# A change to a kernel

A Trainium2 kernel in raw Bass. Each change is traced through the code before it is run; then its result is given, and at the end why.

## The inputs

The reference program's inputs, by name, type and shape:

~~~text
L0_attn_x: float32 [8, 512, 128]
L0_attn_W_in: float32 [4, 128, 776]
L0_attn_conv_w: float32 [4, 512, 4]
L0_attn_conv_b: float32 [4, 512]
L0_attn_dt_bias: float32 [4, 8]
L0_attn_A_log: float32 [4, 8]
L0_attn_D: float32 [4, 8]
L0_attn_gate_norm_w: float32 [4, 256]
L0_attn_W_out: float32 [4, 256, 128]
L0_attn_block_norm_w: float32 [4, 128]
L0_attn_final_norm_w: float32 [128]
L0_ffn_norm_weight: float32 [128]
L0_ffn_router_w: float32 [8, 128]
L0_ffn_sw1: float32 [128, 512]
L0_ffn_sb1: float32 [512]
L0_ffn_sw2: float32 [512, 128]
L0_ffn_sb2: float32 [128]
L0_ffn_ew1: float32 [8, 128, 512]
L0_ffn_eb1: float32 [8, 512]
L0_ffn_ew2: float32 [8, 512, 128]
L0_ffn_eb2: float32 [8, 128]
L0_c: float32 [8, 128]
L0_wmod: float32 [128, 768]
~~~

## The kernel

This version passes the check below. Parts that the changes do not touch are left out, as marked.

~~~python
import concourse.bass as bass
from concourse import mybir
from contextlib import ExitStack
F32 = mybir.dt.float32
BF16 = mybir.dt.bfloat16
F32R = mybir.dt.float32r
ACT = mybir.ActivationFunctionType
ALU = mybir.AluOpType
AX = mybir.AxisListType
P = 128
NB, L, DM = 8, 512, 128
NL, DI, NH, HD, DS = 4, 256, 8, 32, 128
CH = 128
NC = L // CH
NE, HE = 8, 512
STEPS = NL * NB
EXPLN = "natural_log_exp_and_others"
C_WDT, C_BNW, C_CW, C_CB, C_DTB, C_NA, C_D, C_GW = 0, 32, 33, 49, 53, 54, 55, 57
NPAR = 60
NX = NE + 1
HT = HE // P
F_B1, F_B2, F_NW, F_FW, F_RW = 0, NX * HT, NX * HT + NX, NX * HT + NX + 1, NX * HT + NX + 2
NPAR2 = F_RW + NE
K_ID, K_ONE, K_MASK, K_SEL, K_SELX = 0, 128, 256, 768, 1792
K_SELD, K_M1, K_M2, K_EPS5, K_EPS8, K_TRI = 2048, 2080, 2081, 2082, 2083, 2084
NCST = K_TRI + 64
W_COL = [DI, DI + P, 2 * DI, 2 * DI + DS, 0, P]
SILU_TURN = [2, 3, 0, 1, 4, 5]
X0, X1, TB, TC = 0, 1, 2, 3
def wait(eng, sem, value):
    if isinstance(value, int) and value <= 0:
        return
    eng.wait_ge(sem, value)
def build(nc, x, w_in, w_out, par, cst, c_t, wmod, par2, w1, w2, out):
    ctx = ExitStack()
    with ctx:
        scope = [ctx]
        def sb(name, cols, dt=F32, parts=P):
            return scope[0].enter_context(nc.sbuf_tensor(name, [parts, cols], dt))
        def sem(name):
            return ctx.enter_context(nc.semaphore(name))
        bank = [ctx.enter_context(nc.psum_tensor(f"bank{i}", [P, 512], F32)) for i in range(8)]
        h = sb("h", NB * L)
        xT = sb("xT", NB * L)
        PAR = sb("PAR", NL * NPAR)
        CST = sb("CST", NCST)
        MOD = sb("MOD", 48)
# ... lines 48 to 55 left out
        ones_row = sb("ones_row", P)
        PAR2 = sb("PAR2", NPAR2)
        RAW = [sb(f"RAW{w}", NX * HE) for w in range(2)]
        scope[0] = ExitStack()
        WA = [sb(f"WA{t}", P) for t in range(6)]
        WDT = sb("WDT", 32)
        WO_raw, WO = sb("WO_raw", 2 * DM), sb("WO", 2 * DM)
        sqh, lnm, rB, hn = sb("sqh", L), sb("lnm", L), sb("rB", L), sb("hn", L)
        cv = [sb(f"cv{t}", L) for t in range(4)]
# ... lines 65 to 75 left out
        E = [sb(f"E{g}", 512) for g in range(2)]
        M = [sb(f"M{g}", 512) for g in range(2)]
        S = [None] + [sb(f"S{c}", DI) for c in range(1, NC)]
# ... lines 79 to 87 left out
        xn = sb("xn", 2 * L)
        cT, cS, wm = sb("cT", NB), sb("cS", NB), sb("wm", 6 * DM)
        gsg = sb("gsg", 16)
        scope[0].close()
        scope[0] = ctx
        WH = [sb(f"WH{w}", NX * HE, F32R) for w in range(2)]
        WL = [sb(f"WL{w}", NX * HE, F32R) for w in range(2)]
        nH, nL = sb("nH", 2 * L, F32R), sb("nL", 2 * L, F32R)
        hr = [RAW[0][:, t * L:(t + 1) * L] for t in range(HT)]
        hH = [sb(f"hH{t}", L, F32R) for t in range(HT)]
        hL = [sb(f"hL{t}", L, F32R) for t in range(HT)]
        sqf, lnf, rf, nT = sb("sqf", L), sb("lnf", L), sb("rf", L), sb("nT", L)
        pr, prx, rnk, pm, cmb, cr = [sb(n, 32) for n in ("pr", "prx", "rnk", "pm", "cmb", "cr")]
        cgt, ceq = sb("cgt", 256), sb("ceq", 256)
        csum = sb("csum", 4)
        C3 = sb("C3", P, BF16)
        CT = sb("CT", L, BF16, parts=32)
        eb, ec, acc, fo, ob = [RAW[1][:, t * L:(t + 1) * L] for t in range(5)]
        gaf = sb("gaf", NB)
        s_cst, s_x, s_par, s_mod = sem("cst_in"), sem("x_in"), sem("par_in"), sem("mod_in")
        const_v, const_p = sem("const_v"), sem("const_p")
        bn_v, rstd_a, xn_v, xt_mm, xt_ev = sem("bn_v"), sem("rstd_a"), sem("xn_v"), sem("xt_mm"), sem("xt_ev")
        cs_a, mod_mm, mod_v = sem("cs_a"), sem("mod_mm"), sem("mod_v")
        wa = [sem(f"wa{t}") for t in range(6)]
        s_wo, p4_in = sem("wo_in"), sem("p4_in")
        wdt_a, hup, sqh_a, ms_mm, rb_a, hn_v = sem("wdt_a"), sem("hup"), sem("sqh_a"), sem("ms_mm"), sem("rb_a"), sem("hn_v")
        dt_mm, pj_mm, tap_v, silu_a, dtc_v, dta_a, tr_mm = sem("dt_mm"), sem("pj_mm"), sem("tap_v"), sem("silu_a"), sem("dtc_v"), sem("dta_a"), sem("tr_mm")
        g_mm, t_mm, t_ev, d_mm, e_a, m_v, y_mm = sem("g_mm"), sem("t_mm"), sem("t_ev"), sem("d_mm"), sem("e_a"), sem("m_v"), sem("y_mm")
        px_p, st_mm, s_v, e2_mm, e2_a, yi_mm = sem("px_p"), sem("st_mm"), sem("s_v"), sem("e2_mm"), sem("e2_a"), sem("yi_mm")
        dx_v, fin_v, fin_p, wos_a = sem("dx_v"), sem("fin_v"), sem("fin_p"), sem("wos_a")
        sq_a, ss_mm, ry_a, out_mm, o_v = sem("sq_a"), sem("ss_mm"), sem("ry_a"), sem("out_mm"), sem("o_v")
        s_ffw, s_out = sem("ffw_in"), sem("out_done")
        wh_a, wl_v, c3_v = sem("wh_a"), sem("wl_v"), sem("c3_v")
        pa, pv, pm_mm = sem("prep_a"), sem("prep_v"), sem("prep_mm")
        u_mm, r_a, r_v, hi_a, lo_v, dn_mm = sem("u_mm"), sem("r_a"), sem("r_v"), sem("hi_a"), sem("lo_v"), sem("dn_mm")
        cb_mm, eo_a, ec_v, acc_p, fo_v, ft_mm, ob_a = [sem(n) for n in ("cb_mm", "eo_a", "ec_v", "acc_p", "fo_v", "ft_mm", "ob_a")]
        def steps(eng, body):
            body(0, A=True, B=False, C=False, N=True)
            body(1, A=True, B=True, C=False, N=True)
            body(2, A=True, B=True, C=True, N=True)
            with eng.Fori(3, STEPS - 1) as k:
                body(k, A=True, B=True, C=True, N=True)
            body(STEPS - 1, A=True, B=True, C=True, N=False)
            body(STEPS, A=False, B=True, C=True, N=False)
            body(STEPS + 1, A=False, B=False, C=True, N=False)
        def blocks(eng, body):
            body(0, prep=True)
            with eng.Fori(1, NB - 1) as b:
                body(b, prep=True)
            body(NB - 1, prep=False)
        block = ctx.enter_context(nc.Block())
        @block.sync
        def _(sp):
            sp.dma_start(CST[:, :], cst).then_inc(s_cst, 16)
            for q in range(4):
                sp.dma_start(xin[:, q * 1024:(q + 1) * 1024].rearrange("p (n d) -> p n d", d=DM),
                             x[q * 1024:(q + 1) * 1024, :].rearrange("(n p) d -> p n d", p=P)).then_inc(s_x, 16)
            sp.dma_start(cT[:, :], c_t).then_inc(s_mod, 16)
            sp.dma_start(wm[:, :], wmod).then_inc(s_mod, 16)
            sp.dma_start(PAR[:, :], par).then_inc(s_par, 16)
            for t in range(6):
                sp.dma_start(WA[t][:, :], w_in[0, :, W_COL[t]:W_COL[t] + P]).then_inc(wa[t], 16)
            sp.dma_start(PAR2[:, :], par2).then_inc(s_ffw, 16)
            for w, src in enumerate((w1, w2)):
                sp.dma_start(RAW[w][:, :], src).then_inc(s_ffw, 16)
            def body(k, A, B, C, N):
                if B:
                    j = k - 1
                    lj = sp.snap(j // NB)
                    wait(sp, wos_a, 2 * j)
                    sp.wait_ge(s_par, 16)
                    sp.dma_start(WO_raw[:, :].rearrange("p (t n) -> p t n", t=2),
                                 w_out[lj, :, :].rearrange("(t p) n -> p t n", p=P)).then_inc(s_wo, 16)
                if N:
                    ln = sp.snap((k + 1) // NB)
                for t in range(6):
                    if N:
                        wait(sp, pj_mm, 6 * k + t + 1)
                        sp.wait_ge(s_par, 16)
                        sp.dma_start(WA[t][:, :], w_in[ln, :, W_COL[t]:W_COL[t] + P]).then_inc(wa[t], 16)
                if A:
                    wait(sp, dtc_v, 11 * k + 9)
                    wait(sp, e2_mm, 2 * k)
                    for c in range(NC):
                        sp.dma_start(P4[:, c * CH:(c + 1) * CH], p2[32 * c:32 * c + 32, :]).then_inc(p4_in, 16)
            steps(sp, body)
            def store(b):
                sp.wait_ge(ob_a, b + 1)
                sp.wait_ge(s_ffw, 48)
                sp.dma_start(out[bass.ds(b * L, L), :].rearrange("(s p) d -> p s d", p=P),
                             ob.rearrange("p (s d) -> p s d", s=4)).then_inc(s_out, 16)
            store(0)
            with sp.Fori(1, NB) as b:
                store(b)
            sp.wait_ge(s_out, 16 * NB)
        @block.tensor
        def _(pe):
            mm = nc.tensor.matmul
            pe.wait_ge(cs_a, 1)
            pe.wait_ge(s_mod, 32)
            for i in range(6):
                ins = mm(bank[4][:, 8 * i:8 * i + 8], wm[:, i * DM:(i + 1) * DM], cS[:, :], start=True, stop=True)
            ins.then_inc(mod_mm, 1)
            pe.wait_ge(s_cst, 16)
            def turn_input(b):
                for half, free in enumerate((hup, xt_ev)):
                    wait(pe, xn_v, 3 * b + 2 + half)
                    wait(pe, free, b)
                    for n in range(4):
                        ins = nc.tensor.transpose(bank[half][:, n * P:(n + 1) * P],
                                                  xn[:, half * L + n * P:half * L + (n + 1) * P], ident)
                    ins.then_inc(xt_mm, 1)
            turn_input(0)
            with pe.Fori(1, NB) as b:
                turn_input(b)
            def body(k, A, B, C, N):
                j, i2 = k - 1, k - 2
                if A:
                    wait(pe, hn_v, k + 1)
                    wait(pe, wdt_a, k + 1)
                    wait(pe, dta_a, 6 * k)
                    for c in range(NC):
                        ins = mm(bank[4][32 * c:32 * c + 32, 0:CH], WDT[:, :], hn[:, c * CH:(c + 1) * CH],
                                 start=True, stop=True, tile_position=(0, 32 * c))
                    ins.then_inc(dt_mm, 1)
                def project(t):
                    wait(pe, wa[t], 16 * (k + 1))
                    if t < 2:
                        wait(pe, silu_a, 6 * k - 1 + t)
                    else:
                        wait(pe, tap_v, 16 * k + 4 * (t - 1))
                    mm(bank[t % 2][:, :], WA[t][:, :], hn[:, :], start=True, stop=True).then_inc(pj_mm, 1)
                if A:
                    project(0)
                    project(1)
                if C:
                    wait(pe, sq_a, 2 * (i2 + 1))
                    wait(pe, fin_v, 4 * (i2 + 1))
                    mm(bank[3][:, :], mean256[:, :], sqy[0][:, :], start=True, stop=False)
                    mm(bank[3][:, :], mean256[:, :], sqy[1][:, :], start=False, stop=True).then_inc(ss_mm, 1)
                    wait(pe, wos_a, 2 * (i2 + 1))
                    mm(bank[2][:, :], WO[:, 0:DM], y2[0][:, :], start=True, stop=False)
                    mm(bank[2][:, :], WO[:, DM:2 * DM], y2[1][:, :], start=False, stop=True).then_inc(out_mm, 1)
                def turn(c):
                    if c == 0:
                        wait(pe, silu_a, 6 * j + 4)
                        if A:
                            wait(pe, dtc_v, 11 * k + 1)
                        else:
                            wait(pe, dta_a, 6 * k)
# ... lines 238 to 242 left out
                    dst = bank[4 if c % 2 == 0 else 3]
                    for n, t in enumerate((X0, X1, TB)):
                        ins = nc.tensor.transpose(dst[:, n * P:(n + 1) * P], xbc[t][:, c * CH:(c + 1) * CH], ident)
                    ins.then_inc(t_mm, 1)
# ... lines 247 to 266 left out
                def within(c):
                    wait(pe, m_v, 8 * j + 2 * c + 2)
                    wait(pe, px_p, 7 * j + 2 * c + 1)
                    if c == 0:
                        wait(pe, fin_v, 4 * j - 1)
                    for hh in range(NH):
                        q = 32 * (hh % 4)
                        ins = mm(bank[6 + hh // 4][q:q + 32, c * CH:(c + 1) * CH], dtx[c][:, hh * HD:(hh + 1) * HD],
                                 M[hh // 4][:, (hh % 4) * CH:(hh % 4 + 1) * CH], start=True, stop=True,
                                 tile_position=(0, q))
                    ins.then_inc(y_mm, 1)
# ... lines 278 to 312 left out
                if B:
                    wait(pe, m_v, 8 * j + 8)
                    mm(bank[5][:, 128:512], selxb[0:32, 0:P], P4[:, 128:512], start=True, stop=True).then_inc(e2_mm, 1)
                    wait(pe, s_v, 5 * j + 5)
                    for t in range(2):
# ... lines 318 to 322 left out
                if A:
                    wait(pe, dtc_v, 11 * k + 10)
                    if B:
                        wait(pe, s_v, 5 * j + 5)
                    nc.tensor.transpose(bank[4][:, 0:P], dt_[:, :], ident)
                    nc.tensor.transpose(bank[4][:, P:2 * P], wdec[:, :], ident).then_inc(tr_mm, 1)
                if B:
                    wait(pe, e2_a, 2 * j + 1)
                    mm(bank[5][:, 128:512], selxb[0:32, P:2 * P], P4[:, 128:512], start=True, stop=True).then_inc(e2_mm, 1)
                if A:
                    wait(pe, dta_a, 6 * k + 5)
                    wait(pe, dtc_v, 11 * k + 11)
                    mm(bank[4][:, 256:288], onesb[:, :], spend[:, :], start=True, stop=True).then_inc(tr_mm, 1)
                if N:
# ... lines 337 to 346 left out
            def square_mean(n):
                wait(pe, pa, 11 * n + 1)
                wait(pe, pv, 25 * n)
                mm(bank[7][:, :], mean128[:, :], sqf[:, :], start=True, stop=True).then_inc(pm_mm, 1)
            def mean(n):
                wait(pe, pv, 25 * n + 2)
                wait(pe, pa, 11 * n + 2)
                mm(bank[7][:, :], mean128[:, :], xT[:, bass.ds(n * L, L)], start=True, stop=True).then_inc(pm_mm, 1)
            def variance(n):
                wait(pe, pa, 11 * n + 4)
                mm(bank[7][:, :], mean128[:, :], sqf[:, :], start=True, stop=True).then_inc(pm_mm, 1)
            def square_mean_2(n):
                wait(pe, pa, 11 * n + 7)
                mm(bank[7][:, :], mean128[:, :], sqf[:, :], start=True, stop=True).then_inc(pm_mm, 1)
            def logits(n):
                wait(pe, pv, 25 * n + 6)
                for c in range(4):
                    ins = mm(bank[7][:, 8 * c:8 * c + 8], nT[:, c * P:(c + 1) * P], PAR2[:, F_RW:F_RW + NE],
                             start=True, stop=True)
                ins.then_inc(pm_mm, 1)
            def turn_weights(n):
                wait(pe, pv, 25 * n + 24)
                for c in range(4):
                    ins = nc.tensor.transpose(bank[7][:, :].bitcast(BF16)[0:32, c * P:(c + 1) * P],
                                              C3[:, 32 * c:32 * c + 32], idb[:, :])
                ins.then_inc(pm_mm, 1)
            NEXT = {4: square_mean, 11: mean, 16: variance, 24: square_mean_2, 29: logits}
            OWN = {2: turn_weights}
# ... lines 375 to 378 left out
                    down = not (first and e == 0)
                    ep = (e - 1) % NX
                    for t in range(HT):
                        if e == 0 and t == 0:
                            wait(pe, pv, 25 * b + 7)
                            wait(pe, pa, 11 * b + 10)
                        if first and t == 0:
                            wait(pe, wl_v, 2 * e + 1)
                        if t < HT - 1:
                            wait(pe, r_a, 3 * q - 2 + t)
                        else:
                            wait(pe, r_v, q)
                        w = slice(e * HE + t * P, e * HE + (t + 1) * P)
                        nh = nH[:, bass.ds((b % 2) * L, L)]
                        nl = nL[:, bass.ds((b % 2) * L, L)]
                        mm(bank[t][:, :], WH[0][:, w], nh, start=True, stop=False)
                        mm(bank[t][:, :], WH[0][:, w], nl, start=False, stop=False)
                        mm(bank[t][:, :], WL[0][:, w], nh, start=False, stop=True).then_inc(u_mm, 1)
                        if down:
                            down_product(q - 1, ep, t, first)
                        if prep and HT * e + t in NEXT:
                            NEXT[HT * e + t](b + 1)
                        if HT * e + t in OWN:
                            OWN[HT * e + t](b)
                    if down and ep > 0:
                        wait(pe, ec_v, b * NE - 1 if e == 0 else b * NE + ep - 1)
                        if ep == 1:
                            wait(pe, pv, 25 * b + 25)
                            wait(pe, ob_a, b)
                        mm(bank[6][:, :], selb[0:32, (ep - 1) * P:ep * P], CT[:, :],
                           start=True, stop=True).then_inc(cb_mm, 1)
                    if e == 1 and not first:
                        turn_out(b - 1)
            def down_product(q, e, t, first):
                if t == 0:
                    wait(pe, eo_a, q if e == 0 else q - 1)
                    if first:
                        wait(pe, wl_v, 2 * e + 2)
                wait(pe, lo_v, HT * q + t + 1)
                wait(pe, hi_a, HT * q + t + 1)
                w = slice(e * HE + t * P, e * HE + (t + 1) * P)
                dst = bank[4 + e % 2]
                mm(dst[:, :], WH[1][:, w], hH[t][:, :], start=(t == 0), stop=False)
                mm(dst[:, :], WH[1][:, w], hL[t][:, :], start=False, stop=False)
                mm(dst[:, :], WL[1][:, w], hH[t][:, :], start=False, stop=(t == HT - 1)).then_inc(dn_mm, 1)
            def turn_out(b):
                wait(pe, fo_v, b + 1)
                wait(pe, ec_v, NE * (b + 1))
                for c in range(4):
                    ins = nc.tensor.transpose(bank[6][:, c * P:(c + 1) * P], fo[:, c * P:(c + 1) * P], ident)
                ins.then_inc(ft_mm, 1)
            for piece in NEXT.values():
                piece(0)
            blocks(pe, body_ff)
            for t in range(HT):
                down_product(NB * NX - 1, NX - 1, t, False)
            wait(pe, ec_v, NB * NE - 1)
            mm(bank[6][:, :], selb[0:32, (NE - 1) * P:NE * P], CT[:, :],
               start=True, stop=True).then_inc(cb_mm, 1)
            turn_out(NB - 1)
        @block.scalar
        def _(act):
            f = nc.scalar.activation
            act.wait_ge(s_mod, 32)
            f(cS[:, :], cT[:, :], ACT.Silu).then_inc(cs_a, 1)
            nc.scalar.preload_act_table_set(EXPLN)
            act.wait_ge(s_par, 16)
            act.wait_ge(s_cst, 16)
            na = PAR[:, :].rearrange("p (l n) -> p l n", n=NPAR)[:, :, C_NA]
            f(na, na, ACT.Exp).then_inc(rstd_a, 1)
            act.wait_ge(bn_v, 64)
            f(lnv[:, :], mv[:, :].rearrange("p (n two) -> p n two", two=2)[:, :, 1], ACT.Ln, bias=eps5).then_inc(rstd_a, 1)
            act.wait_ge(rstd_a, 2)
            f(rstd[:, :], lnv[:, :], ACT.Exp, scale=-0.5).then_inc(rstd_a, 1)
            act.wait_ge(mod_v, 6)
            with act.Fori(0, NB) as b:
                hb = act.snap(b * L)
                act.wait_ge(xt_mm, 2 * b + 1)
                f(h[:, bass.ds(hb, L)], bank[0][:, :], ACT.Identity, scale=MOD[:, bass.ds(b + 8, 1)],
                  bias=MOD[:, bass.ds(b, 1)]).then_inc(hup, 1)
                act.wait_ge(xt_mm, 2 * b + 2)
                f(xT[:, bass.ds(hb, L)], bank[1][:, :], ACT.Copy).then_inc(xt_ev, 1)
            def norm_square(n):
                wait(act, dt_mm, n)
                f(WDT[:, :], PAR[:, bass.ds(n // NB * NPAR + C_WDT, 32)], ACT.Copy).then_inc(wdt_a, 1)
                wait(act, hup, n + 1)
                wait(act, ms_mm, n)
                f(sqh[:, :], h[:, bass.ds(n % NB * L, L)], ACT.Square).then_inc(sqh_a, 1)
            def norm_root(n):
                wait(act, ms_mm, n + 1)
                wait(act, hn_v, n)
                f(lnm[:, :], bank[5][:, :], ACT.Ln, bias=eps5).then_inc(rb_a, 1)
                wait(act, rb_a, 2 * n + 1)
                f(rB[:, :], lnm[:, :], ACT.Exp, scale=-0.5).then_inc(rb_a, 1)
            def body(k, A, B, C, N):
                j, i2 = k - 1, k - 2
                if C:
                    for t in range(2):
                        wait(act, fin_p, 4 * i2 + 2 + 2 * t)
                        wait(act, ss_mm, i2)
                        f(sqy[t][:, :], y2[t][:, :], ACT.Square).then_inc(sq_a, 1)
                nc.scalar.preload_act_table_set(EXPLN)
                if C:
# ... lines 482 to 486 left out
                if A:
                    wait(act, dtc_v, 11 * k + 1)
                    f(ax[:, :], u[:, :], ACT.Abs).then_inc(dta_a, 1)
                    wait(act, dta_a, 6 * k + 1)
# ... lines 491 to 493 left out
                def decay_exp(i):
                    wait(act, d_mm, 8 * j + i + 1)
                    wait(act, m_v, 8 * j + i - 1)
                    f(E[i % 2][:, :], bank[2 + i % 2][:, :], ACT.Exp).then_inc(e_a, 1)
# ... lines 498 to 506 left out
                if A:
                    wait(act, dtc_v, 11 * k + 4)
                    f(ecs[:, :], cum[:, :], ACT.Exp, scale=-1.0, bias=cum[:, CH - 1:CH]).then_inc(dta_a, 1)
                if B:
                    for i in range(4, 6):
                        decay_exp(i)
                    wait(act, s_wo, 16 * (j + 1))
                    wait(act, out_mm, j)
                    gw = act.snap(j // NB * NPAR + C_GW)
                    for t in range(2):
                        f(WO[:, t * DM:(t + 1) * DM], WO_raw[:, t * DM:(t + 1) * DM], ACT.Copy,
                          scale=PAR[:, bass.ds(gw + t, 1)]).then_inc(wos_a, 1)
                    for i in range(6, 8):
# ... lines 520 to 522 left out
                if B:
                    wait(act, e2_mm, 2 * j + 1)
                    wait(act, fin_v, 4 * j)
                    f(E2[0][:, :], bank[5][:, 128:512], ACT.Exp).then_inc(e2_a, 1)
# ... lines 527 to 530 left out
                if B:
                    wait(act, e2_mm, 2 * j + 2)
                    f(E2[1][:, :], bank[5][:, 128:512], ACT.Exp).then_inc(e2_a, 1)
                if A:
# ... lines 535 to 539 left out
                if A:
                    for turn, t in enumerate((TB, TC, X0, X1)):
                        wait(act, tap_v, 16 * k + 4 * (t + 1))
                        if t == TB:
# ... lines 544 to 555 left out
            steps(act, body)
            act.wait_ge(s_ffw, 48)
            act.wait_ge(hup, NB + STEPS)
            act.wait_ge(fin_v, 4 * STEPS)
            for e in range(NX):
                for w in range(2):
                    cs = slice(e * HE, (e + 1) * HE)
                    f(WH[w][:, cs], RAW[w][:, cs], ACT.Copy).then_inc(wh_a, 1)
            def root(n, count, eps):
                f(lnf[:, :], bank[7][:, :], ACT.Ln, bias=eps).then_inc(pa, 1)
                wait(act, pa, 11 * n + count)
                f(rf[:, :], lnf[:, :], ACT.Exp, scale=-0.5).then_inc(pa, 1)
            def square_h(n):
                f(sqf[:, :], h[:, bass.ds(n * L, L)], ACT.Square).then_inc(pa, 1)
            def root_h(n):
                wait(act, pm_mm, 6 * n + 1)
                root(n, 2, eps5)
            def square_x(n):
                wait(act, pv, 25 * n + 3)
                f(sqf[:, :], nT[:, :], ACT.Square).then_inc(pa, 1)
            def root_x(n):
                wait(act, pm_mm, 6 * n + 3)
                root(n, 5, eps5)
            def square_m(n):
                wait(act, pv, 25 * n + 5)
                f(sqf[:, :], nT[:, :], ACT.Square).then_inc(pa, 1)
            def root_m(n):
                wait(act, pm_mm, 6 * n + 4)
                root(n, 8, eps8)
            def halve(n):
                wait(act, pv, 25 * n + 6)
                f(nH[:, bass.ds((n % 2) * L, L)], nT[:, :], ACT.Copy).then_inc(pa, 1)
            def exp_logits(n):
                wait(act, pm_mm, 6 * n + 5)
                f(pr[:, :], bank[7][:, 0:32], ACT.Exp, scale=-1.0).then_inc(pa, 1)
            NEXT = {2: square_h, 6: root_h, 14: square_x, 18: root_x, 22: square_m, 26: root_m, 28: halve, 31: exp_logits}
            def finish(q, e):
                wait(act, dn_mm, HT * (q + 1))
                if e == 0:
                    f(acc, bank[4][:, :], ACT.Identity, bias=PAR2[:, F_B2:F_B2 + 1]).then_inc(eo_a, 1)
                else:
                    f(eb, bank[4 + e % 2][:, :], ACT.Identity,
                      bias=PAR2[:, F_B2 + e:F_B2 + e + 1]).then_inc(eo_a, 1)
            def body_ff(b, prep):
                first = isinstance(b, int) and b == 0
                for e in range(NX):
                    q = b * NX + e
                    for t in range(HT):
                        if t < HT - 1:
                            wait(act, u_mm, HT * q + t + 1)
                            wait(act, lo_v, HT * (q - 1) + t + 1)
                            f(hr[t], bank[t][:, :], ACT.Relu,
                              bias=PAR2[:, F_B1 + HT * e + t:F_B1 + HT * e + t + 1]).then_inc(r_a, 1)
                            wait(act, r_a, 3 * q + t + 1)
                        else:
# ... lines 611 to 627 left out
            def copy_out(b):
                wait(act, ft_mm, b + 1)
                wait(act, s_out, 16 * b)
                f(ob, bank[6][:, :], ACT.Copy).then_inc(ob_a, 1)
# ... lines 632 to 638 left out
        def _(dve):
            tt, ts, stt = nc.vector.tensor_tensor, nc.vector.tensor_scalar, nc.vector.scalar_tensor_tensor
            cp = nc.vector.tensor_copy
            nc.vector.memset(mean128[:, :], 1.0 / DM).then_inc(const_v, 1)
            nc.vector.memset(mean256[:, :], 1.0 / DI).then_inc(const_v, 1)
            nc.vector.memset(ones_row[:, :], 1.0).then_inc(const_v, 1)
# ... lines 645 to 651 left out
            dve.wait_ge(s_x, 64)
            with dve.Fori(0, 32) as n:
                nc.vector.bn_stats(bst[:, bass.ds(n * 6, 6)], xin[:, bass.ds(n * P, P)]).then_inc(bn_v, 1)
            dve.wait_ge(bn_v, 32)
# ... lines 656 to 675 left out
            def normalise(b):
                xb = xin[:, bass.ds(b * L, L)]
                xnv = xn[:, 0:L].rearrange("p (n d) -> p n d", d=DM)
                mean = mv[:, bass.ds(b * 8, 8)].rearrange("p (n two) -> p n two", two=2)[:, :, 0:1].to_broadcast([P, 4, DM])
                rs = rstd[:, bass.ds(b * 4, 4)].unsqueeze(2).to_broadcast([P, 4, DM])
                wait(dve, xt_mm, 2 * b)
                tt(xnv, xb.rearrange("p (n d) -> p n d", d=DM), mean, ALU.subtract).then_inc(xn_v, 1)
                wait(dve, xn_v, 3 * b + 1)
                tt(xnv, xnv, rs, ALU.mult).then_inc(xn_v, 1)
                cp(xn[:, L:2 * L], xb).then_inc(xn_v, 1)
            normalise(0)
            with dve.Fori(1, NB) as b:
                normalise(b)
            def body(k, A, B, C, N):
                j, i2 = k - 1, k - 2
                if A:
                    pk = dve.snap(k // NB * NPAR)
                    wait(dve, dt_mm, k + 1)
                    ts(u[:, :], bank[4][:, 0:CH], PAR[:, bass.ds(pk + C_DTB, 1)], None, ALU.add).then_inc(dtc_v, 1)
                def convolve(t):
                    cw = pk + C_CW + 4 * t
                    wait(dve, pj_mm, 6 * k + t + 1)
                    wait(dve, silu_a, 6 * (k - 1) + SILU_TURN[t] + 1)
                    src = bank[t % 2]
                    ts(cv[t][:, :], src[:, :], PAR[:, bass.ds(cw + 3, 1)], PAR[:, bass.ds(pk + C_CB + t, 1)],
                       ALU.mult, ALU.add).then_inc(tap_v, 1)
                    for s in range(1, 4):
                        wait(dve, tap_v, 16 * k + 4 * t + s)
                        stt(out=cv[t][:, s:L], in0=src[:, 0:L - s], scalar=PAR[:, bass.ds(cw + 3 - s, 1)],
                            in1=cv[t][:, s:L], op0=ALU.mult, op1=ALU.add).then_inc(tap_v, 1)
                def apply_decay(i):
                    c = i // 2
                    wait(dve, e_a, 8 * j + i + 1)
                    if i == 0:
                        wait(dve, g_mm, j + 1)
                    wait(dve, y_mm, 4 * j + c)
                    tt(M[i % 2][:, :].rearrange("p (n t) -> p n t", n=4),
                       E[i % 2][:, :].rearrange("p (n t) -> p n t", n=4),
                       bank[5][:, c * CH:(c + 1) * CH].unsqueeze(1).to_broadcast([P, 4, CH]),
                       ALU.mult).then_inc(m_v, 1)
# ... lines 716 to 724 left out
                if B:
                    pj = dve.snap(j // NB * NPAR)
                    for t in range(2):
                        wait(dve, silu_a, 6 * j + 3 + t)
                        wait(dve, fin_p, 4 * j - 2 + 2 * t)
                        ts(yt[t][:, :], xbc[t][:, :], PAR[:, bass.ds(pj + C_D + t, 1)], None, ALU.mult).then_inc(dx_v, 1)
                if A:
                    wait(dve, dta_a, 6 * k + 3)
                    wait(dve, tr_mm, 2 * k)
                    stt(out=dt_[:, :], in0=u[:, :], scalar=0.0, in1=ln1[:, :], op0=ALU.max, op1=ALU.add).then_inc(dtc_v, 1)
                if B:
                    apply_decay(0)
                if A:
                    wait(dve, dtc_v, 11 * k + 2)
                    ts(dA[:, :], dt_[:, :], PAR[:, bass.ds(pk + C_NA, 1)], None, ALU.mult).then_inc(dtc_v, 1)
                if B:
                    apply_decay(1)
                if A:
                    wait(dve, dtc_v, 11 * k + 3)
                    nc.vector.tensor_tensor_scan(cum[:, :], ones_row[:, :], dA[:, :], 0.0, ALU.mult, ALU.add).then_inc(dtc_v, 1)
                    convolve(2)
                    cp(p0[:, :], cum[:, :]).then_inc(dtc_v, 1)
                if B:
                    apply_decay(2)
                if A:
                    wait(dve, dtc_v, 11 * k + 5)
                    stt(out=r1[:, :], in0=p0[:, :], scalar=CST[:, K_M1:K_M1 + 1], in1=cum[:, :],
                        op0=ALU.mult, op1=ALU.add).then_inc(dtc_v, 1)
                if B:
                    apply_decay(3)
                if A:
                    wait(dve, dtc_v, 11 * k + 6)
                    cp(p1[:, :], r1[:, :]).then_inc(dtc_v, 1)
                    convolve(3)
                    wait(dve, dtc_v, 11 * k + 7)
                    stt(out=r2[:, :], in0=p1[:, :], scalar=CST[:, K_M2:K_M2 + 1], in1=r1[:, :],
                        op0=ALU.mult, op1=ALU.add).then_inc(dtc_v, 1)
                if B:
                    apply_decay(4)
                if A:
                    wait(dve, dtc_v, 11 * k + 8)
                    wait(dve, p4_in, 64 * k)
                    cp(p2[:, :], r2[:, :]).then_inc(dtc_v, 1)
                if B:
                    apply_decay(5)
                if A:
                    wait(dve, dta_a, 6 * k + 4)
                    tt(wdec[:, :], dt_[:, :], ecs[:, :], ALU.mult).then_inc(dtc_v, 1)
                    wait(dve, dtc_v, 11 * k + 9)
                    ts(spend[:, :], CST[:, K_SELD:K_SELD + 32], p2[:, CH - 1:CH], None, ALU.mult).then_inc(dtc_v, 1)
                if B:
                    apply_decay(6)
                    apply_decay(7)
                    wait(dve, st_mm, 2 * j + 1)
                    wait(dve, yi_mm, 2 * j)
                    cp(S[1][:, :], bank[4][:, 0:DI]).then_inc(s_v, 1)
                    for c in range(2, NC):
                        wait(dve, s_v, 5 * j + 2 * c - 3)
                        tt(stmp[:, :].rearrange("p (h d) -> p h d", h=NH), S[c - 1][:, :].rearrange("p (h d) -> p h d", h=NH),
                           dec[:, (c - 1) * NH:c * NH].unsqueeze(2).to_broadcast([P, NH, HD]), ALU.mult).then_inc(s_v, 1)
                        wait(dve, s_v, 5 * j + 2 * c - 2)
                        if c == 3:
                            wait(dve, st_mm, 2 * j + 2)
                        new = bank[4][:, DI:2 * DI] if c == 2 else bank[4][:, 0:DI]
                        tt(S[c][:, :], stmp[:, :], new, ALU.add).then_inc(s_v, 1)
                    for t in range(2):
                        if t == 0:
                            wait(dve, y_mm, 4 * j + 4)
                        wait(dve, dx_v, 2 * j + 1 + t)
                        tt(yt[t][:, :], yt[t][:, :], bank[6 + t][:, :], ALU.add).then_inc(fin_v, 1)
                        wait(dve, yi_mm, 2 * j + 1 + t)
                        wait(dve, e2_a, 2 * j + 1 + t)
                        tt(ti[t][:, :], bank[2 + t][:, 128:512], E2[t][:, :], ALU.mult).then_inc(fin_v, 1)
                if N:
                    norm_apply(k + 1)
            def norm_apply(n):
                wait(dve, rb_a, 2 * n + 2)
                wait(dve, pj_mm, 6 * n)
                stt(out=hn[:, :], in0=h[:, bass.ds(n % NB * L, L)], scalar=PAR[:, bass.ds(n // NB * NPAR + C_BNW, 1)],
                    in1=rB[:, :], op0=ALU.mult, op1=ALU.mult).then_inc(hn_v, 1)
            norm_apply(0)
            steps(dve, body)
            dve.wait_ge(hup, NB + STEPS)
            tt(gaf[:, :], MOD[:, 16:24], PAR2[:, F_FW:F_FW + 1].to_broadcast([P, NB]), ALU.mult).then_inc(c3_v, 1)
            nc.vector.memset(C3[:, :], 0.0).then_inc(c3_v, 1)
            dve.wait_ge(c3_v, 2)
            def v(ins, n=0, own=None):
                ins.then_inc(pv, 1)
                if own:
                    wait(dve, pv, 25 * n + own)
            def four(t):
                return t[:, :].rearrange("p (s e) -> p s e", s=4)
            def pairs(t):
                return t[:, :].rearrange("p (s e f) -> p s e f", s=4, e=NE)
            def add_mamba(n):
                xb = xT[:, bass.ds(n * L, L)]
                wait(dve, pa, 11 * n + 3)
                wait(dve, pv, 25 * n - 18)
                v(stt(out=nT[:, :], in0=h[:, bass.ds(n * L, L)], scalar=gaf[:, bass.ds(n, 1)], in1=rf[:, :],
                      op0=ALU.mult, op1=ALU.mult), n, 1)
                v(tt(xb, nT[:, :], xb, ALU.add), n, 2)
            def centre(n):
                wait(dve, pm_mm, 6 * n + 2)
                v(tt(nT[:, :], xT[:, bass.ds(n * L, L)], bank[7][:, :], ALU.subtract))
            def modulate(n):
                wait(dve, pa, 11 * n + 6)
                v(tt(nT[:, :], nT[:, :], rf[:, :], ALU.mult), n, 4)
                v(ts(nT[:, :], nT[:, :], MOD[:, bass.ds(n + 32, 1)], MOD[:, bass.ds(n + 24, 1)], ALU.mult, ALU.add))
            def scale(n):
                wait(dve, pa, 11 * n + 9)
                v(stt(out=nT[:, :], in0=nT[:, :], scalar=PAR2[:, F_NW:F_NW + 1], in1=rf[:, :], op0=ALU.mult, op1=ALU.mult))
            def halve(n):
                par = bass.ds((n % 2) * L, L)
                wait(dve, pa, 11 * n + 10)
                v(tt(nL[:, par], nT[:, :], nH[:, par].bitcast(F32), ALU.subtract))
            def sigmoid(n):
                wait(dve, pa, 11 * n + 11)
                v(ts(prx[:, :], pr[:, :], 1.0, None, ALU.add), n, 8)
                v(nc.vector.reciprocal(pm[:, :], prx[:, :]), n, 9)
            def rank(n):
                inner, outer = four(pm).unsqueeze(2).to_broadcast([P, 4, NE, NE]), four(pm).unsqueeze(3).to_broadcast([P, 4, NE, NE])
                tri = CST[:, K_TRI:K_TRI + 64].rearrange("p (e f) -> p e f", e=NE).unsqueeze(1).to_broadcast([P, 4, NE, NE])
                v(tt(pairs(cgt), inner, outer, ALU.is_gt))
                v(tt(pairs(ceq), inner, outer, ALU.is_equal), n, 11)
                v(tt(pairs(ceq), pairs(ceq), tri, ALU.mult), n, 12)
                v(tt(cgt[:, :], cgt[:, :], ceq[:, :], ALU.add), n, 13)
                v(nc.vector.tensor_reduce(rnk[:, :], cgt[:, :].rearrange("p (q f) -> p q f", f=NE), AX.X, ALU.add), n, 14)
            def routing(n):
                v(stt(out=pm[:, :], in0=rnk[:, :], scalar=1.5, in1=pm[:, :], op0=ALU.is_lt, op1=ALU.mult), n, 15)
                v(nc.vector.tensor_reduce(csum[:, :], four(pm), AX.X, ALU.add), n, 16)
                v(ts(csum[:, :], csum[:, :], 1e-6, None, ALU.add), n, 17)
                v(nc.vector.reciprocal(csum[:, :], csum[:, :]), n, 18)
                v(tt(four(cmb), four(pm), csum[:, :].unsqueeze(2).to_broadcast([P, 4, NE]), ALU.mult), n, 19)
            def parts(n):
                c3 = C3[:, :].rearrange("p (s q e) -> p s q e", s=4, q=4)
                wait(dve, pm_mm, 6 * n)
                v(cp(c3[:, :, 0, :], four(cmb)), n, 20)
                v(tt(four(cr), four(cmb), c3[:, :, 0, :], ALU.subtract), n, 21)
                v(cp(c3[:, :, 1, :], four(cr)), n, 22)
                v(tt(four(cr), four(cr), c3[:, :, 1, :], ALU.subtract), n, 23)
                v(cp(c3[:, :, 2, :], four(cr)))
            def weights_in(n):
                wait(dve, pm_mm, 6 * n + 6)
                wait(dve, cb_mm, NE * n)
                v(cp(CT[:, :], bank[7][:, :].bitcast(BF16)[0:32, 0:L]))
            NEXT = {8: add_mamba, 12: centre, 20: modulate, 27: scale, 29: halve, 32: sigmoid, 33: rank, 34: routing, 35: parts}
            OWN = {4: weights_in}
            def weigh(q, b, e):
                count = NE * b + e
                wait(dve, cb_mm, count)
                wait(dve, eo_a, q + 1)
                wait(dve, acc_p, count - 1)
                tt(ec, bank[6][:, :], eb, ALU.mult).then_inc(ec_v, 1)
            def finish(b):
                wait(dve, acc_p, NE * (b + 1))
                wait(dve, ft_mm, b)
                stt(out=fo, in0=acc, scalar=MOD[:, bass.ds(b + 40, 1)], in1=xT[:, bass.ds(b * L, L)],
                    op0=ALU.mult, op1=ALU.add).then_inc(fo_v, 1)
            def body_ff(b, prep):
                first = isinstance(b, int) and b == 0
                for e in range(NX):
                    q = b * NX + e
                    for t in range(HT):
                        if t == HT - 1:
                            wait(dve, u_mm, HT * q + t + 1)
                            wait(dve, hi_a, HT * q)
                            wait(dve, lo_v, HT * q)
                            ts(hr[t], bank[t][:, :], PAR2[:, F_B1 + HT * e + t:F_B1 + HT * e + t + 1], 0.0,
                               ALU.add, ALU.max).then_inc(r_v, 1)
                        if t == 1:
# ... lines 895 to 909 left out
            for e in range(NX):
                for w in range(2):
                    cs = slice(e * HE, (e + 1) * HE)
                    wait(dve, wh_a, 2 * e + w + 1)
                    tt(WL[w][:, cs], RAW[w][:, cs], WH[w][:, cs].bitcast(F32), ALU.subtract).then_inc(wl_v, 1)
            for piece in NEXT.values():
                piece(0)
# ... lines 917 to 921 left out
        def _(pool):
            tt = nc.gpsimd.tensor_tensor
            def body(k, A, B, C, N):
                j, i2 = k - 1, k - 2
                if C:
                    hb = h[:, bass.ds(i2 % NB * L, L)]
                    wait(pool, o_v, i2 + 1)
                    tt(hb, hb, o_sb[:, :], ALU.add).then_inc(hup, 1)
                if B:
                    wait(pool, dta_a, 6 * k - 1)
                    for c in range(NC):
                        xv = xtok[c][:, 0:DI].rearrange("p (h d) -> p h d", h=NH)
                        wait(pool, t_ev, 4 * j + c + 1)
                        wait(pool, y_mm, 4 * j - 3 + c)
                        tt(dtx[c][:, :].rearrange("p (h d) -> p h d", h=NH), xv,
                           DTW[:, 32 * c:32 * c + NH].unsqueeze(2).to_broadcast([P, NH, HD]), ALU.mult).then_inc(px_p, 1)
                        if c < NC - 1:
                            if c == 0:
                                wait(pool, st_mm, 2 * j)
                            tt(xw[c][:, :].rearrange("p (h d) -> p h d", h=NH), xv,
                               DTW[:, P + 32 * c:P + 32 * c + NH].unsqueeze(2).to_broadcast([P, NH, HD]),
                               ALU.mult).then_inc(px_p, 1)
                if B:
                    for t in range(2):
                        wait(pool, fin_v, 4 * j + 2 + 2 * t)
                        tt(yt[t][:, 128:512], yt[t][:, 128:512], ti[t][:, :], ALU.add).then_inc(fin_p, 1)
                        wait(pool, fin_p, 4 * j + 1 + 2 * t)
                        wait(pool, silu_a, 6 * j + 5 + t)
                        wait(pool, out_mm, j)
                        tt(y2[t][:, :], yt[t][:, :], zs[:, bass.ds((j % 2) * 2 * L + t * L, L)], ALU.mult).then_inc(fin_p, 1)
            steps(pool, body)
            def add_expert(count, b):
                wait(pool, ec_v, count)
                wait(pool, eo_a, NX * b + 1)
                tt(acc, acc, ec, ALU.add).then_inc(acc_p, 1)
            for e in range(1, NX):
                add_expert(e, 0)
            with pool.Fori(1, NB) as b:
                for e in range(1, NX):
                    add_expert(NE * b + e, b)
def constants():
    import numpy as np
    c = np.zeros((P, NCST), np.float32)
    p, t = np.arange(P)[:, None], np.arange(P)[None, :]
    c[:, K_ID:K_ID + P] = p == t
    c[:, K_ONE:K_ONE + P] = 1.0
    c[:, K_MASK:K_MASK + 512] = np.tile(np.where(t >= p, 0.0, -1e30), (1, 4))
    row, head = p % 32, p % 8
    used = row < 24
    c[:, K_SEL:K_SEL + 1024] = used & (head == np.arange(1024)[None, :] // P)
    c[:, K_SELX:K_SELX + 256] = used & (head == np.arange(256)[None, :] // HD)
    q = np.arange(32)[None, :]
    c[:, K_SELD:K_SELD + 32] = used & (head == q % 8) & (p // 32 == q // 8)
    c[:, K_M1] = -(row[:, 0] >= 8).astype(np.float32)
    c[:, K_M2] = -(row[:, 0] >= 16).astype(np.float32)
    c[:, K_EPS5], c[:, K_EPS8] = 1e-5, 1e-8
    e = np.arange(64)[None, :]
    c[:, K_TRI:K_TRI + 64] = (e % 8) < (e // 8)
    return c
def parameters(v):
    import numpy as np
    out = np.zeros((P, NL, NPAR), np.float32)
    w_dt = v["L0_attn_W_in"][:, :, 768:776]
    for part in range(3):
        out[:, :, C_WDT + 8 * part:C_WDT + 8 * part + 8] = w_dt.transpose(1, 0, 2)
        for c in range(NC):
            q = 32 * c + 8 * part
            out[q:q + 8, :, C_DTB] = v["L0_attn_dt_bias"].T
            out[q:q + 8, :, C_NA] = v["L0_attn_A_log"].T
    out[:, :, C_BNW] = v["L0_attn_block_norm_w"].T
    cw = v["L0_attn_conv_w"].reshape(NL, 4, P, 4)
    out[:, :, C_CW:C_CW + 16] = cw.transpose(2, 0, 1, 3).reshape(P, NL, 16)
    out[:, :, C_CB:C_CB + 4] = v["L0_attn_conv_b"].reshape(NL, 4, P).transpose(2, 0, 1)
    out[:, :, C_D:C_D + 2] = np.repeat(v["L0_attn_D"], HD, axis=1).reshape(NL, 2, P).transpose(2, 0, 1)
    out[:, :, C_GW:C_GW + 2] = v["L0_attn_gate_norm_w"].reshape(NL, 2, P).transpose(2, 0, 1)
    return out.reshape(P, NL * NPAR)
def feed_forward(v):
    import numpy as np
    out = np.zeros((P, NPAR2), np.float32)
    b1 = np.concatenate([v["L0_ffn_sb1"][None], v["L0_ffn_eb1"]])
    out[:, F_B1:F_B1 + NX * HT] = b1.reshape(NX * HT, P).T
    out[:, F_B2:F_B2 + NX] = np.concatenate([v["L0_ffn_sb2"][None], v["L0_ffn_eb2"]]).T
    out[:, F_NW] = v["L0_ffn_norm_weight"]
    out[:, F_FW] = v["L0_attn_final_norm_w"]
    out[:, F_RW:F_RW + NE] = v["L0_ffn_router_w"].T
    w1 = np.concatenate([v["L0_ffn_sw1"][None], v["L0_ffn_ew1"]]).transpose(1, 0, 2).reshape(P, NX * HE)
    w2 = np.concatenate([v["L0_ffn_sw2"][None], v["L0_ffn_ew2"]]).reshape(NX, HT, P, DM)
    w2 = w2.transpose(2, 0, 1, 3).reshape(P, NX * HE)
    return out, np.ascontiguousarray(w1), np.ascontiguousarray(w2)
def kernel(**inputs):
    import numpy as np
    import concourse.bacc as bacc
    from concourse.bass_utils import run_bass_kernel_spmd
    v = {n: np.asarray(a) for n, a in inputs.items()}
    par2, w1, w2 = feed_forward(v)
    arrays = {
        "x_in": v["L0_attn_x"].reshape(NB * L, DM),
        "w_in": v["L0_attn_W_in"],
        "w_out": v["L0_attn_W_out"],
        "par_in": parameters(v),
        "cst_in": constants(),
        "c_in": np.ascontiguousarray(v["L0_c"].T),
        "wmod_in": v["L0_wmod"],
        "par2_in": par2,
        "w1_in": w1,
        "w2_in": w2,
    }
    arrays = {n: np.ascontiguousarray(a) for n, a in arrays.items()}
    nc = bacc.Bacc("TRN2", target_bir_lowering=False, num_devices=1)
    args = [nc.dram_tensor(n, a.shape, mybir.dt.from_np(a.dtype), kind="ExternalInput").ap() for n, a in arrays.items()]
    out = nc.dram_tensor("out", (NB * L, DM), F32, kind="ExternalOutput").ap()
    build(nc, *args, out)
    r = run_bass_kernel_spmd(nc, [arrays], core_ids=[0])
    return r.results[0]["out"].reshape(NB, L, DM)
~~~

## The check

Each version is built for the chip and then run in the instruction-level simulator with its race detector on. The run must end, and the outputs must be finite and agree with the reference within bounds. A version can fail by a data race, a semaphore race, a deadlock, NaN or inf, wrong values, a read of memory that it has not written, or a refusal by the build. The simulator fills memory that was never written with NaN and refuses most reads of bytes that still belong to an earlier tile. The race detector takes semaphore waits and drains, with what follows from them, as order. Queue order serves between TensorE's matmuls and transposes, except in the row-tile case below; on another engine it does not order a compute instruction's write after an earlier compute instruction's read, whatever the distance. It also counts as data races, when nothing orders them, two engines on one PSUM bank and 32-partition quadrant, reads included; two matmuls from different row tiles of one tiling mode into one bank and quadrant; and two Pool instructions in which different Q7 cores both read or both write the same 16 partitions, the cores being counted from each operand's start partition. A wait on an engine's compute instruction covers its earlier compute instructions. Most reads of SBUF or PSUM bytes last written under another tensor's name are refused, padding included.

## Change 1, to the kernel above

~~~diff
--- before.py
+++ after.py
@@ -138,6 +138,8 @@
         block = ctx.enter_context(nc.Block())
         @block.sync
         def _(sp):
+            def rows(src, at, n):
+                return src[bass.ds(at, P * n)].rearrange("(p n) -> p n", n=n)
             sp.dma_start(CST[:, :], cst).then_inc(s_cst, 16)
             for q in range(4):
                 sp.dma_start(xin[:, q * 1024:(q + 1) * 1024].rearrange("p (n d) -> p n d", d=DM),
@@ -146,28 +148,24 @@
             sp.dma_start(wm[:, :], wmod).then_inc(s_mod, 16)
             sp.dma_start(PAR[:, :], par).then_inc(s_par, 16)
             for t in range(6):
-                sp.dma_start(WA[t][:, :], w_in[0, :, W_COL[t]:W_COL[t] + P]).then_inc(wa[t], 16)
-            sp.dma_start(PAR2[:, :], par2).then_inc(s_ffw, 16)
-            for w, src in enumerate((w1, w2)):
-                sp.dma_start(RAW[w][:, :], src).then_inc(s_ffw, 16)
+                sp.dma_start(WA[t][:, :], rows(w_in, t * P * P, P)).then_inc(wa[t], 16)
             def body(k, A, B, C, N):
                 if B:
                     j = k - 1
-                    lj = sp.snap(j // NB)
+                    at_j = sp.snap(j // NB * (2 * DM * P))
                     wait(sp, wos_a, 2 * j)
-                    sp.wait_ge(s_par, 16)
-                    sp.dma_start(WO_raw[:, :].rearrange("p (t n) -> p t n", t=2),
-                                 w_out[lj, :, :].rearrange("(t p) n -> p t n", p=P)).then_inc(s_wo, 16)
+                    sp.dma_start(WO_raw[:, :], rows(w_out, at_j, 2 * DM)).then_inc(s_wo, 16)
                 if N:
-                    ln = sp.snap((k + 1) // NB)
+                    at = [sp.snap((k + 1) // NB * (6 * P * P) + t * P * P) for t in range(6)]
                 for t in range(6):
                     if N:
                         wait(sp, pj_mm, 6 * k + t + 1)
-                        sp.wait_ge(s_par, 16)
-                        sp.dma_start(WA[t][:, :], w_in[ln, :, W_COL[t]:W_COL[t] + P]).then_inc(wa[t], 16)
-                if A:
-                    wait(sp, dtc_v, 11 * k + 9)
-                    wait(sp, e2_mm, 2 * k)
+                        sp.dma_start(WA[t][:, :], rows(w_in, at[t], P)).then_inc(wa[t], 16)
+                if A:
+                    decays_ready, p4_read = sp.snap(11 * k + 9), sp.snap(2 * k)
+                    wait(sp, dtc_v, decays_ready)
+                    if B:
+                        wait(sp, e2_mm, p4_read)
                     for c in range(NC):
                         sp.dma_start(P4[:, c * CH:(c + 1) * CH], p2[32 * c:32 * c + 32, :]).then_inc(p4_in, 16)
             steps(sp, body)
@@ -1008,6 +1006,9 @@
     w2 = np.concatenate([v["L0_ffn_sw2"][None], v["L0_ffn_ew2"]]).reshape(NX, HT, P, DM)
     w2 = w2.transpose(2, 0, 1, 3).reshape(P, NX * HE)
     return out, np.ascontiguousarray(w1), np.ascontiguousarray(w2)
+def projection(v):
+    import numpy as np
+    return np.stack([v["L0_attn_W_in"][:, :, c:c + P] for c in W_COL], axis=1).reshape(-1)
 def kernel(**inputs):
     import numpy as np
     import concourse.bacc as bacc
@@ -1016,8 +1017,8 @@
     par2, w1, w2 = feed_forward(v)
     arrays = {
         "x_in": v["L0_attn_x"].reshape(NB * L, DM),
-        "w_in": v["L0_attn_W_in"],
-        "w_out": v["L0_attn_W_out"],
+        "w_in": projection(v),
+        "w_out": v["L0_attn_W_out"].reshape(NL, 2, P, DM).transpose(0, 2, 1, 3).reshape(-1),
         "par_in": parameters(v),
         "cst_in": constants(),
         "c_in": np.ascontiguousarray(v["L0_c"].T),
~~~

### Trace

1. The hunks in order.
 - Hunk 1 adds `rows(src, at, n)`, which takes P*n flat DRAM elements as [P, n].
 - Hunk 2, preamble: the six first `WA[t]` loads read flat `w_in`. The `PAR2` load and the two `RAW[w]` loads, each `.then_inc(s_ffw, 16)`, are deleted.
 - Hunk 2, B part: `WO_raw` is loaded flat at `at_j`; `s_par` wait gone.
 - Hunk 2, N part: six snapped offsets `at[t]`; `s_par` wait gone.
 - Hunk 2, A part: wait values for `dtc_v` and `e2_mm` are snapped, and the `e2_mm` wait sits under `if B`.
 - Hunks 3 and 4: host side, `projection(v)` and a transposed flat `w_out`.

2. Does the flat `w_in` hold the right weights? `np.stack(..., axis=1)` over W_COL gives [NL, 6, 128, 128], flattened. Layer l, block t starts at l*6*16384 + t*16384. The code uses `(k + 1) // NB * (6 * P * P) + t * P * P`.
 - k=0: layer 0, offsets 0, 16384, ... 81920.
 - k=7: (8)//8 = 1, so offset 98304 + t*16384.
 - k=30 (last N inside the loop): 31//8 = 3, top end 3*98304 + 81920 + 16384 = 393216, exactly the array's size.
 Row p takes elements p*128 to p*128+127, which is input row p of that column block. Values and bounds close.

3. Does flat `w_out` match `WO_raw`? [NL,2,P,DM] transposed (0,2,1,3) is [NL,P,2,DM]. Row p holds t=0 then t=1, 256 values, as the old `"(t p) n -> p t n"` form produced. The layer stride is 2*128*128 = 32768, the same as `2 * DM * P`. At j=31 the offset is 98304 and the end 131072, the array's size. Closed.

4. Can a `WA` load now race, without `s_par`? The load writes WA[t] and reads only `w_in`; PAR is not touched. The overwrite is held by `wait(sp, pj_mm, 6 * k + t + 1)`, the increment of the matmul that read WA[t]. That matmul waited `wa[t]` at 16*(k+1), so the next 16 starts after the previous 16 is complete. At k=0, pj_mm 1 to 6; at k=30, 181 to 186. One load per semaphore is in flight, as the Trainium skill's DMA page advises, since two in flight can fill each other's count. Closed.

5. Can a `WO_raw` load race? j=0 waits 0 and is the first write. At j=10 it waits wos_a 20, both scaled copies of step 9, and ACT passed `s_wo` 16*10 before those. ACT's own PAR reads follow `act.wait_ge(s_par, 16)` at its start. Closed.

6. Does `if B` lose an order on P4? A without B occurs only at k=0, where the old value was 0 and was skipped by `wait`. At k=1 the wait is e2_mm 2, both products of j=0, the last readers of P4. At k=31 it is 62. `dtc_v` 11k+9 is still the copy into `p2` (u, dt_, dA, cum, p0, r1, p1, r2, p2 is the ninth). Snapping changes only where the value is computed. The number of live registers on SP rises to about nine or ten; nothing printed shows a limit there.

7. Who now writes `PAR2`, `RAW[0]` and `RAW[1]`, and who raises `s_ffw`? The deleted lines were `sp.dma_start(PAR2[:, :], par2).then_inc(s_ffw, 16)` and the loop over `(w1, w2)`. They gave 16 + 32 = 48. No added line issues these loads or names `s_ffw`. The parameters `par2`, `w1`, `w2` have no other printed use in `build`. Could a left-out line raise it? Those lines are unchanged. The old waits of 48 match the three deleted loads exactly, so the deleted loads account for the whole count.

8. Waits that went with the deleted block: `act.wait_ge(s_ffw, 48)` after `steps(act, body)`, and `sp.wait_ge(s_ffw, 48)` in `store`. Both stand. The semaphore stays at 0, so ACT stops after its last step, before `f(WH[w][:, cs], RAW[w][:, cs], ACT.Copy)`. `wh_a` stays 0, DVE stops at `wait(dve, wh_a, 1)` at the latest. `wl_v` and `pa` stay 0, and PE stops at `wait(pe, pa, 11 * n + 1)` with n=0. Pool stops at `wait(pool, ec_v, 1)`. SP stops at `wait_ge(ob_a, 1)`. Nothing can release any of them.

9. Can another failure be met earlier? After its steps DVE waits only `hup` at NB + STEPS = 40, which the first phase can reach, and then reads `PAR2[:, F_FW:F_FW + 1]` into `gaf`. PAR2 is never written, so this would be a read of unwritten memory if DVE gets there. In the version that passes, that read had to be ordered after the PAR2 DMA. The DMA page of the Trainium skill says a later DMA on a queue does not prove an earlier one complete, so some wait on `s_ffw` upstream of DVE is needed. No printed line before `gaf` supplies it; DVE's early lines are partly left out. With such a wait DVE would stop there on `s_ffw`, which is again a hang. Without it, the unwritten read comes first. That point stays open.

10. Weighing. Layouts, offsets and reuse waits of the new loads hold. The certain fault is `s_ffw` at 0 against waits for 48: ACT can never pass, and no output row is stored. The rival is DVE's read of unwritten PAR2, possible but dependent on unseen lines. The forecast is that the run does not end: a deadlock on `s_ffw`.

Verdict before the run: it deadlocks (chance of passing: 2 in 100).

### Result

The version read memory that it had not written, or went out of bounds.

~~~text
RuntimeError: Attempt to read data for sbuf tensor PAR2 (id: 20) accessed memory that's uninitialized
~~~

## Trying a fix

Steps 7 and 9 name it: the message's `PAR2` is what `gaf` reads, and its load was deleted with both `RAW[w]` loads. The repair must restore all three, 48 counts on `s_ffw`, and order DVE's read after them by a wait of its own.

~~~diff
--- before.py
+++ after.py
@@ -150,4 +150,7 @@
             for t in range(6):
                 sp.dma_start(WA[t][:, :], rows(w_in, t * P * P, P)).then_inc(wa[t], 16)
+            sp.dma_start(PAR2[:, :], par2).then_inc(s_ffw, 16)
+            for w, src in enumerate((w1, w2)):
+                sp.dma_start(RAW[w][:, :], src).then_inc(s_ffw, 16)
             def body(k, A, B, C, N):
                 if B:
@@ -804,4 +807,5 @@
             steps(dve, body)
             dve.wait_ge(hup, NB + STEPS)
+            dve.wait_ge(s_ffw, 48)
             tt(gaf[:, :], MOD[:, 16:24], PAR2[:, F_FW:F_FW + 1].to_broadcast([P, NB]), ALU.mult).then_inc(c3_v, 1)
             nc.vector.memset(C3[:, :], 0.0).then_inc(c3_v, 1)
~~~

The three loads write `PAR2` and both `RAW` tensors and bring `s_ffw` to exactly 48, so the waits on ACT, SP and now DVE can pass. The added wait asks for the final total, so no later increment disturbs it. The flat layouts and the P4 wait were traced as sound. The remaining risk is an order that the removed `s_par` waits supplied, or a fault in the second phase that the early stop hid. Chance of passing: 88 in 100.

The patched version passed the check.

The run confirms that the restored loads bring `s_ffw` to 48 and that the kernel ends with right values; the patched version was not run on a chip. The patch cures the fault and takes back only the deletion of the three loads. `dve.wait_ge(s_ffw, 48)` was not tested alone, and the kernel before the change passed with no such printed wait. The "must" before the patch is therefore shown for the loads, but not for this wait. That `gaf` is the reader is likely: the message names none.

## Why change 1 failed

The check refuses a read at the attempt, while a deadlock shows only once nothing can proceed. DVE's only printed wait between its steps and `gaf` is for `hup` at 8 + 32 = 40, and none of those increments needs `s_ffw`. Before the change the load supplied the bytes, and waits on later SP loads may have given the order (inferred).

A chip would be harmed too (not run): `gaf` would take stale bytes, and ACT would wait for ever on a semaphore at 0.

The trace in hindsight. Steps 7 and 8 found the missing loads and a real hang. Step 9 found the likely failing read, then weakened it by claiming that "some wait on `s_ffw` upstream of DVE is needed", and step 10 ranked the hang first. A pass of the old kernel does not prove such a wait, and the run shows that none held the reader.

The printed order decided it: ACT's wait comes after its own `steps(act, body)`, so it holds back no `hup` increment that DVE needs. Step 8 placed DVE's stop at `wait(dve, wh_a, 1)` "at the latest", which lies beyond the `gaf` read.

The hang is a second, later fault with the same origin. The patched version lacks it, since its three loads give 48. The layout, bounds and reuse counts of steps 2 to 6 hold.

To carry over. When a change drops a load together with its semaphore increments, follow each engine to its first read of that buffer and to its first wait on that semaphore. A reader that no such wait holds back meets unwritten memory before the hang is seen.
